# A change to a kernel

A Trainium2 kernel in raw Bass. Each change is traced through the code before it is run; then its result is given, and at the end why.

## The inputs

The reference program's inputs, by name, type and shape:

~~~text
x: float32 [6250, 128]
src: int32 [100000]
dst: int32 [100000]
edge_attr_16: float32 [100000, 16]
edge_attr_64: float32 [100000, 64]
edge_type_16: int32 [100000]
edge_weight: float32 [100000]
node_vec: float32 [6250]
L0_gnn_W_rel: float32 [3, 16, 128, 128]
L0_gnn_b_rel: float32 [3, 128]
L0_gnn_W_loop: float32 [3, 128, 128]
L0_gnn_W_gat: float32 [3, 128, 128]
L0_gnn_attn_l: float32 [3, 4, 32]
L0_gnn_attn_r: float32 [3, 4, 32]
L0_gnn_b_gat: float32 [3, 128]
L0_gnn_W_fuse: float32 [256, 128]
L0_gnn_b_fuse: float32 [128]
L0_gnn_W_gate: float32 [129, 128]
L0_gnn_b_gate: float32 [128]
L1_gnn_W1: float32 [128, 128]
L1_gnn_b1: float32 [128]
L1_gnn_g1: float32 [128]
L1_gnn_bt1: float32 [128]
L1_gnn_We1: float32 [256, 128]
L1_gnn_be1: float32 [128]
L1_gnn_We2: float32 [128, 1]
L1_gnn_be2: float32 [1]
L1_gnn_Wn1: float32 [128, 128]
L1_gnn_bn1: float32 [128]
L1_gnn_Wn2: float32 [128, 1]
L1_gnn_bn2: float32 [1]
L1_gnn_Wg: float32 [256, 128]
L1_gnn_bg: float32 [128]
L1_gnn_g2: float32 [128]
L1_gnn_bt2: float32 [128]
L2_gnn_W_lin: float32 [128, 128]
L2_gnn_W_edge: float32 [128, 16]
L2_gnn_att_src: float32 [1, 4, 32]
L2_gnn_att_dst: float32 [1, 4, 32]
L2_gnn_att_edge: float32 [1, 4, 32]
L2_gnn_bias: float32 [128]
L2_gnn_ln_gamma: float32 [128]
L2_gnn_ln_beta: float32 [128]
L3_gnn_Wt: float32 [1, 64]
L3_gnn_bt: float32 [64]
L3_gnn_Wq1: float32 [128, 128]
L3_gnn_bq1: float32 [128]
L3_gnn_Wk1: float32 [128, 128]
L3_gnn_bk1: float32 [128]
L3_gnn_Wv1: float32 [128, 128]
L3_gnn_bv1: float32 [128]
L3_gnn_We1: float32 [128, 128]
L3_gnn_Wskip1: float32 [128, 128]
L3_gnn_bskip1: float32 [128]
L3_gnn_Wq2: float32 [128, 128]
L3_gnn_bq2: float32 [128]
L3_gnn_Wk2: float32 [128, 128]
L3_gnn_bk2: float32 [128]
L3_gnn_Wv2: float32 [128, 128]
L3_gnn_bv2: float32 [128]
L3_gnn_We2: float32 [128, 128]
L3_gnn_Wskip2: float32 [128, 128]
L3_gnn_bskip2: float32 [128]
~~~

## The kernel

This version passes the check below. Parts that the changes do not touch are left out, as marked.

~~~python
from contextlib import ExitStack
import concourse.bass as bass
from concourse import mybir
F32 = mybir.dt.float32
BF16 = mybir.dt.bfloat16
I32 = mybir.dt.int32
U32 = mybir.dt.uint32
ALU = mybir.AluOpType
ACT = mybir.ActivationFunctionType
AX = mybir.AxisListType.X
P = 128
NODES, EDGES, D = 6250, 100000, 128
RELS, HEADS, DH = 16, 4, 32
# ... lines 14 to 23 left out
GPS = 4
ST = GPS * GT
NGROUPS = (EDGES + NBINS * (GE - 1)) // GE
NSUPER = -(-NGROUPS // GPS)
NGROUPS = NSUPER * GPS
# ... lines 29 to 31 left out
RING = 4
# ... lines 33 to 63 left out
def park(engine):
    engine.nop(nofuse=True)
# ... lines 66 to 69 left out
def bins_of(t):
    return bass.ds(t * NB, NB)
# ... lines 72 to 79 left out
class Pass:
# ... lines 81 to 96 left out
    def gathers_before(self, slots=RING):
        before = list(self.g.seen)
        for u in range(NSUPER):
# ... lines 100 to 152 left out
def attention_sources(g, name, inp, w_z, flip_w, w_src, w_dst, layer=None):
    a, nc = g.a, g.nc
    rel = layer is not None
    with Pass(g, name) as p:
# ... lines 157 to 181 left out
        with nc.Block() as block:
            @block.sync
            def _(sp):
# ... lines 185 to 196 left out
                def step(t):
                    if not rel:
                        sp.wait_ge(rows_ready, t + 1)
                        park(sp)
                        sp.dma_start(tab[:, bins_of(t), :], zrow[:, :, :]).then_inc(rows_out, 16)
                        return
                    for j in range(NB):
                        at = bass.ds(t * NB + j, 1)
                        sp.wait_ge(even_kept, t * NB + j + 1)
                        park(sp)
# ... lines 207 to 209 left out
                        park(sp)
# ... lines 211 to 412 left out
def gated_sources(g):
    a, nc = g.a, g.nc
    with Pass(g, "source1") as p:
# ... lines 416 to 427 left out
        with nc.Block() as block:
            @block.sync
            def _(sp):
# ... lines 431 to 441 left out
                def step(t):
                    sp.wait_ge(rows_ready, t + 1)
                    park(sp)
                    sp.wait_ge(a_kept, t + 1)
                    park(sp)
# ... lines 447 to 617 left out
def conv_sources(g, k, inp):
    a, nc = g.a, g.nc
    with Pass(g, f"source3{k}") as p:
# ... lines 621 to 628 left out
        with nc.Block() as block:
            @block.sync
            def _(sp):
# ... lines 632 to 635 left out
                def step(t):
                    sp.wait_ge(rows_ready, t + 1)
                    park(sp)
# ... lines 639 to 679 left out
                    v.tensor_tensor(g.acc[:, bins_of(t), 0:D], bank_tiles(g, 0), over_bins(b["skip"]), ALU.add
                                    ).then_inc(taken, 1)
                    d.end(PER)
                steps(v, NSTEPS, step)
def conv_close(g, last):
    nc = g.nc
    with Pass(g, f"close3{int(last)}") as p:
        y, square, stat = p.buffer("y"), p.buffer("square"), p.buffer("stat", (P, 4, NB))
        denom = p.buffer("denom", (P, NB, HEADS))
        chain, variance_ready, deviation_ready = (p.semaphore("chain"), p.semaphore("variance_ready"),
                                                  p.semaphore("deviation_ready"))
        written = p.semaphore("result_written")
        PER = ATTENDED_LINKS + (3 + NORM_LINKS if last else 1)
        with nc.Block() as block:
            if last:
                @block.scalar
                def _(act):
                    steps(act, NSTEPS, lambda t: deviation(act, stat, variance_ready, t + 1, deviation_ready))
                @block.sync
                def _(sp):
                    sp.wait_ge(chain, NSTEPS * PER)
                    full = (NBINS - 1) * P
                    sp.dma_start(g.out[0:full, :].rearrange("(b p) c -> p b c", p=P), g.x[:, 0:NBINS - 1, :]
                                 ).then_inc(written, 16)
                    sp.dma_start(g.out[full:NODES, :], g.x[0:LAST, NBINS - 1, :]).then_inc(written, 16)
                    sp.wait_ge(written, 32)
            @block.vector
            def _(v):
                def step(t):
                    d = Chain(v, chain, t * PER)
                    attended(v, d, g, t, y, denom)
                    skip = g.acc[:, bins_of(t), 0:D]
                    if last:
                        d.link(v.tensor_tensor(y[:, :, :], y[:, :, :], skip, ALU.add))
                        d.link(v.tensor_tensor(y[:, :, :], y[:, :, :], g.x[:, bins_of(t), :], ALU.add))
                        normalise(v, d, y, square, stat, variance_ready, deviation_ready, t + 1)
                        d.link(v.tensor_scalar(g.x[:, bins_of(t), :], y[:, :, :], 1.0, None, ALU.mult))
                    else:
                        d.link(v.tensor_tensor(g.h[:, bins_of(t), :], y[:, :, :], skip, ALU.add))
                    d.end(PER)
                steps(v, NSTEPS, step)
def superblocks(engine, step):
    def full(q, s):
        n, m = s + 2, s + 1
        step((q + n // RING, n % RING), (q + m // RING, m % RING), (q, s))
    step((0, 0), None, None)
    step((0, 1), (0, 0), None)
    for s in range(RING):
        full(0, s)
    with engine.Fori(1, (NSUPER - 2) // RING) as q:
        for s in range(RING):
            full(q, s)
    end = (NSUPER - 2) // RING
    step(None, (end, 1), (end, 0))
    step(None, None, (end, 1))
def superblock_pairs(engine, step):
    step((0, 0), None)
    for s in range(RING):
        step(after((0, s)), (0, s))
    full = (NSUPER - 1) // RING
    with engine.Fori(1, full) as q:
        for s in range(RING):
            step(after((q, s)), (q, s))
    for s in range(NSUPER - 1 - RING * full):
        step(after((full, s)), (full, s))
    step(None, (full, NSUPER - 1 - RING * full))
def number(qs):
    return qs[0] * RING + qs[1]
def after(qs):
    return (qs[0] + (qs[1] + 1) // RING, (qs[1] + 1) % RING)
def tiles_of(u):
    return bass.ds(u * ST, ST)
def load_bin(engine, g, u, k):
    return engine.value_load(g.bin_row[0:1, bass.ds(u * GPS + k, 1)], min_val=0, max_val=NBINS - 1)
def load_bins(engine, g, u):
    return [load_bin(engine, g, u, k) for k in range(GPS)]
def make_onehot(v, g, u, onehot, onehot_made, place1=None):
    place1 = g.place1[:, :] if place1 is None else place1
    v.tensor_tensor(onehot[:, :, :], place1.unsqueeze(1).to_broadcast([P, ST, P]),
                    g.places[:, tiles_of(u)].unsqueeze(2).to_broadcast([P, ST, P]), ALU.is_equal
                    ).then_inc(onehot_made, 1)
def gather_rows(pool, g, table, index, ring, rows, ring_kept, sums_made, gathered):
    R, TURN = len(rows), 2 * RING
    def fetch(u, s):
        pool.tensor_copy(ring[:, s * ST:(s + 1) * ST], index[:, tiles_of(u)]).then_inc(ring_kept, 1)
    def one(q, s, more=True):
        u = q * TURN + s
        hold(pool, sums_made, GPS * (u - R + 1))
        park(pool)
        if more:
            fetch(u + 1, (s + 1) % TURN)
        pool.wait_ge(ring_kept, u + 1)
        park(pool)
        for j in range(ST):
            pool.indirect_dma_start(out=rows[s % R][:, j, :], out_offset=None, in_=table,
                                    in_offset=bass.IndirectOffsetOnAxis(ap=ring[:, s * ST + j:s * ST + j + 1], axis=0)
                                    ).then_inc(gathered[s % R], 16)
    fetch(0, 0)
    for s in range(TURN):
        one(0, s)
    with pool.Fori(1, NSUPER // TURN) as q:
        for s in range(TURN):
            one(q, s)
    left = NSUPER % TURN
    for s in range(left):
        one(NSUPER // TURN, s, more=s < left - 1)
def attention_edges(g, name, table, index, scored_edges=False, conv=None):
    a, nc = g.a, g.nc
    Z = 0 if scored_edges else D
    W = Z + ZW
    A0 = 0 if conv is None and not scored_edges else Z
    ACC0 = D - Z + A0
    with Pass(g, name) as p:
        spare = g.h[:, :, :].rearrange("p b c -> p (b c)")
        rows = [spare[:, s * ST * W:(s + 1) * ST * W].rearrange("p (t c) -> p t c", c=W) for s in range(RING - 1)]
        rows.append(p.buffer("rows3", (P, ST, W))[:, :, :])
        ring = p.buffer("ring", (P, 2 * RING * ST), U32)
        onehot = [p.buffer(f"onehot{s}", (P, ST, P)) for s in range(RING)]
        if conv is None:
            flippedT = [p.buffer(f"onehotT{s}", (P, ST, P), BF16) for s in range(2)]
            narrow = p.buffer("narrow_onehot", (P, ST, P), BF16)
            narrow_made = p.semaphore("narrow_made")
        else:
            room = g.edge_score[:, :, :].rearrange("p t h -> p (t h)")
            flippedT = [p.buffer("onehotT0", (P, ST, P))[:, :, :],
                        room[:, 2 * ST * P:3 * ST * P].rearrange("p (t c) -> p t c", c=P)]
        score = [p.buffer(f"score{s}", (P, ST, HEADS)) for s in range(2)]
        arg, spread = p.buffer("arg", (P, ST, HEADS)), p.buffer("spread", (P, ST, HEADS))
        fresh = [p.buffer(f"fresh{s}", (HEADS, SLOTS_SB + 1), BF16) for s in range(2)]
        top = [p.buffer(f"top{s}", (HEADS, SLOTS_SB)) for s in range(2)]
        fall = p.buffer("fall", (HEADS, 1))
        rate = [p.buffer(f"rate{s}", (P, HEADS)) for s in range(2)]
        factor = p.buffer("factor", (P, HEADS))
        gathered, seen = g.gathered, p.gathers_before()
        (ring_kept, onehot_made, onehot_flipped, flipped_kept, dst_spread, score_made, score_turned, rising_made, top_made,
         fall_made, top_turned, arg_made, weight_made, weight_kept, rate_made, sums_scaled, rows_weighted, sums_made, sums_taken,
         chain, cleared) = (p.semaphore(n) for n in (
             "ring_kept", "onehot_made", "onehot_flipped", "flipped_kept", "dst_spread", "score_made", "score_turned",
             "rising_made", "top_made", "fall_made", "top_turned", "arg_made", "weight_made", "weight_kept", "rate_made", "sums_scaled",
             "rows_weighted", "sums_made", "sums_taken", "chain", "cleared"))
        fresh_in = [p.semaphore(f"fresh_in{s}") for s in range(2)]
        if conv is not None:
            w_e = p.buffer("w_e", (P, D))
            feat = room[:, 0:2 * ST * P].rearrange("p (s c) -> p s c", s=2)
            feat_in = [p.semaphore(f"feat_in{s}") for s in range(2)]
            w_in, half_ready, half_taken = p.semaphore("w_in"), p.semaphore("half_ready"), p.semaphore("half_taken")
        flip_b = g.bank[0]
        narrow_b, dst_b = flip_b[:, 0:512].bitcast(BF16), flip_b[:, 512:512 + 3 * ST * HEADS]
        score_b = g.bank[1]
        top_b, fall_b = g.bank[2][:, 0:ST * HEADS], g.bank[2][:, ST * HEADS:(ST + 1) * HEADS]
        place_b, weight_b = g.bank[2][:, P:2 * P], g.bank[2][:, 2 * P:2 * P + ST * HEADS]
        weight_t = weight_b.rearrange("p (t h) -> p t h", h=HEADS)
        sum_b = [g.bank[2][:, 512:512 + W - A0], g.bank[3][:, 512:512 + W - A0], g.bank[3][:, 0:W - A0]]
        def zrows(s):
            return rows[s][:, :, Z:Z + ZW].rearrange("p b (h z) -> p b h z", h=HEADS)
        def loads(n):
            return 16 * (n[0] * (RING // 2) + (n[1] // 2 + 1))
        with nc.Block() as block:
            @block.gpsimd
            def _(pool):
                gather_rows(pool, g, table, index, ring, rows, ring_kept, sums_made, gathered)
            @block.sync
            def _(sp):
                if conv is not None:
                    sp.dma_start(w_e[:, :], a[f"L3_gnn_We{conv}"]).then_inc(w_in, 16)
                def load(q, s):
                    u = q * 2 + s
                    if conv is not None:
                        hold(sp, half_ready, 2 * (u - 1))
                        park(sp)
                        sp.dma_start(feat[:, s, :], g.edge_feat[:, bass.ds(u * (ST * P), ST * P)]
                                     ).then_inc(feat_in[s], 16)
                    hold(sp, top_made, u - 1)
                    park(sp)
                    sp.dma_start(fresh[s][:, :], g.fresh_d[bass.ds(u * SLOTS_SB, SLOTS_SB + 1)].partition_broadcast(HEADS)
                                 ).then_inc(fresh_in[s], 16)
                load(0, 0)
                load(0, 1)
                with sp.Fori(1, NSUPER // 2) as q:
                    load(q, 0)
                    load(q, 1)
            @block.tensor
            def _(pe):
                if conv is not None:
                    pe.wait_ge(w_in, 16)
                def flip_onehot(n):
                    u, s = number(n), n[1]
                    hold(pe, flipped_kept, u)
                    if conv is None:
# ... lines 869 to 871 left out
                    else:
                        pe.wait_ge(onehot_made, u + 1)
                        hold(pe, half_taken, 2 * u)
                        for j in range(ST):
                            ins = pe.transpose(flip_b[:, j * P:(j + 1) * P], onehot[s][:, j, :], g.ident[:, :])
                    ins.then_inc(onehot_flipped, 1)
                def spread_dst(n, bins):
                    u, s = number(n), n[1] % 2
                    pe.wait_ge(flipped_kept, u + 1)
                    hold(pe, score_made, u)
                    for j in range(ST):
                        ins = pe.matmul(dst_b[:, j * 3 * HEADS:(j + 1) * 3 * HEADS], flippedT[s][:, j, :],
                                        dst_parts(g)[:, bass.ds(bins[j // GT], 1), 0:3 * HEADS]
                                        .rearrange("p b c -> p (b c)"), start=True, stop=True)
                    ins.then_inc(dst_spread, 1)
                def spread_half(n, half, bins):
                    u, s = number(n), n[1] % 2
# ... lines 889 to 892 left out
                    for j in range(ST // 2):
                        tile = half * (ST // 2) + j
                        pe.matmul(flip_b[:, j * P:(j + 1) * P], flippedT[s][:, tile, :],
                                  g.dst[:, bass.ds(bins[tile // GT], 1), :].rearrange("p b c -> p (b c)"),
# ... lines 897 to 900 left out
                def turn_scores(n):
                    u, s = number(n), n[1] % 2
# ... lines 903 to 907 left out
                def turn_top(m):
                    u, s = number(m), m[1] % 2
                    pe.wait_ge(fall_made, u + 1)
                    hold(pe, arg_made, u)
                    hold(pe, rate_made, u)
                    park(pe)
                    for j in range(ST):
                        pe.transpose(top_b[:, j * HEADS:(j + 1) * HEADS], top[s][:, j * P:(j + 1) * P],
                                     g.ident[0:HEADS, 0:HEADS])
                    pe.matmul(fall_b, fall[:, 0:1].to_broadcast([HEADS, P]), g.ident[0:HEADS, 0:HEADS],
                              start=True, stop=True).then_inc(top_turned, 1)
                def sum_group(o, k):
                    u, s = number(o), o[1]
                    if k == 0:
                        pe.wait_ge(rows_weighted, u + 1)
                        pe.wait_ge(weight_kept, u + 1)
                        hold(pe, sums_taken, GPS * u)
                    if k == 3:
                        pe.wait_ge(sums_taken, GPS * u + 1)
                    for j in range(k * GT, (k + 1) * GT):
                        ins = pe.matmul(sum_b[k % 3], onehot[s][:, j, :], rows[s][:, j, A0:W],
                                        start=j == k * GT, stop=j == (k + 1) * GT - 1)
                    ins.then_inc(sums_made, 1)
                def step(n, m, o):
                    bins = []
                    if o:
                        for k in range(GPS - 1):
                            sum_group(o, k)
                    if n:
                        flip_onehot(n)
                        bins += [load_bin(pe, g, number(n), k) for k in range(GPS)]
                    if o:
                        sum_group(o, 3)
                    if n and conv is None:
                        spread_dst(n, bins)
                    if n and conv is not None:
                        spread_half(n, 0, bins)
                    if m:
                        turn_top(m)
                    if n and conv is not None:
                        spread_half(n, 1, bins)
                    if n:
                        turn_scores(n)
                superblocks(pe, step)
            @block.scalar
            def _(act):
                def narrow_ahead(n):
                    act.wait_ge(onehot_made, number(n) + 1)
                    hold(act, onehot_flipped, number(n))
                    act.activation(narrow[:, :, :].rearrange("p t c -> p (t c)"),
                                   onehot[n[1]][:, :, :].rearrange("p t c -> p (t c)"), ACT.Copy
                                   ).then_inc(narrow_made, 1)
                def step(n, m, o):
                    if n:
                        u, s = number(n), n[1] % 2
                        act.wait_ge(onehot_flipped, u + 1)
                        if conv is None:
                            hold(act, dst_spread, u - 1)
                        else:
                            hold(act, half_ready, 2 * (u - 1))
                        act.activation(flippedT[s][:, :, :].rearrange("p t c -> p (t c)"),
                                       narrow_b[:, :] if conv is None else flip_b[:, :], ACT.Copy).then_inc(flipped_kept, 1)
                    if m:
                        u, s = number(m), m[1]
                        act.wait_ge(top_turned, u + 1)
                        hold(act, sums_scaled, u - 1)
                        act.activation(rate[s % 2][:, :], fall_b, ACT.Exp).then_inc(rate_made, 1)
                        act.wait_ge(arg_made, u + 1)
                        hold(act, rows_weighted, u)
                        act.activation(weight_b, arg[:, :, :].rearrange("p t h -> p (t h)"), ACT.Exp).then_inc(weight_made, 1)
                        act.activation(zrows(s)[:, :, :, DH], arg[:, :, :], ACT.Exp).then_inc(weight_kept, 1)
                    if n and conv is None:
                        narrow_ahead(after(n))
                if conv is None:
                    narrow_ahead((0, 0))
                superblocks(act, step)
            @block.vector
            def _(v):
                v.memset(top[1][:, :], 0.0).then_inc(cleared, 1)
                v.tensor_copy(place_b, g.place1[:, :]).then_inc(cleared, 1)
                v.wait_ge(cleared, 2)
                LA = 3 if scored_edges else 2
                LB = 0
                LC = 1
                def onehot_ahead(n):
                    hold(v, sums_made, GPS * (number(n) - RING + 1))
                    make_onehot(v, g, number(n), onehot[n[1]], onehot_made, place_b)
                def convolve_half(n, half, c):
                    u, s = number(n), n[1]
                    if half == 0:
                        v.wait_ge(gathered[s], seen[s] + 16 * ST * (n[0] + 1))
                    tiles = slice(half * (ST // 2), (half + 1) * (ST // 2))
                    v.wait_ge(half_ready, 2 * u + half + 1)
                    e = flip_b[:, 512:1024].rearrange("p (t c) -> p t c", c=D)
                    qd = flip_b[:, 0:512].rearrange("p (t c) -> p t c", c=D)
                    kr = rows[s][:, tiles, 0:D]
                    zr = zrows(s)[:, tiles, :, 0:DH]
                    v.tensor_tensor(zr, zr, e.rearrange("p t (h c) -> p t h c", h=HEADS), ALU.add)
                    c.link(v.tensor_tensor(kr, kr, e, ALU.add))
                    v.tensor_tensor(kr, kr, qd, ALU.mult).then_inc(half_taken, 1)
                def scan_up(m):
                    u, s = number(m), m[1] % 2
                    v.wait_ge(score_turned, u + 1)
                    v.wait_ge(fresh_in[s], loads(m))
                    v.tensor_tensor_scan(score_b[0:HEADS, :], fresh[s][:, 0:SLOTS_SB], score_b[0:HEADS, :],
                                         top[1 - s][:, SLOTS_SB - 1:SLOTS_SB], ALU.add, ALU.max).then_inc(rising_made, 1)
                def scan_down(m):
                    u, s = number(m), m[1] % 2
                    hold(v, top_turned, u - 1)
                    v.wait_ge(rising_made, u + 1)
                    v.tensor_tensor_scan(top[s][:, ::-1], fresh[s][:, SLOTS_SB:0:-1], score_b[0:HEADS, ::-1], -BIG,
                                         ALU.add, ALU.max).then_inc(top_made, 1)
                def find_fall(m):
                    u, s = number(m), m[1] % 2
                    v.wait_ge(top_made, u + 1)
                    hold(v, top_turned, u)
                    v.tensor_scalar(fall[:, :], top[1 - s][:, SLOTS_SB - 1:SLOTS_SB], top[s][:, 0:1], 0.0,
                                    ALU.subtract, ALU.min).then_inc(fall_made, 1)
                def subtract_top(m):
                    u, s = number(m), m[1]
                    v.wait_ge(rate_made, u + 1)
                    hold(v, weight_kept, u)
                    v.tensor_tensor(arg[:, :, :].rearrange("p t h -> p (t h)"),
                                    score[s % 2][:, :, :].rearrange("p t h -> p (t h)"), top_b, ALU.subtract
                                    ).then_inc(arg_made, 1)
                def make_score(n, c):
                    u, s = number(n), n[1]
                    sc = score[s % 2][:, :, :]
                    if conv is not None:
                        v.wait_ge(half_taken, 2 * u + 2)
                        v.tensor_reduce(sc, rows[s][:, :, 0:D].rearrange("p t (h c) -> p t h c", h=HEADS), AX, ALU.add
                                        ).then_inc(score_made, 1)
                        return
                    v.wait_ge(gathered[s], seen[s] + 16 * ST * (n[0] + 1))
                    v.wait_ge(dst_spread, u + 1)
                    c.link(v.tensor_reduce(spread[:, :, :].rearrange("p t h -> p (t h)"),
                                           dst_b.rearrange("p (b k) -> p b k", k=3), AX, ALU.add))
                    c.link(v.tensor_tensor(sc, zrows(s)[:, :, :, DH], spread[:, :, :], ALU.add))
                    if scored_edges:
                        c.link(v.tensor_tensor(sc, sc, g.edge_score[:, tiles_of(u), :], ALU.add))
                    v.scalar_tensor_tensor(sc, sc, 0.2, sc, ALU.mult, ALU.max).then_inc(score_made, 1)
                def weigh_rows(m):
                    u, s = number(m), m[1]
                    v.wait_ge(weight_made, u + 1)
                    zr = zrows(s)[:, :, :, 0:DH]
                    v.tensor_tensor(zr, zr, weight_t.unsqueeze(3).to_broadcast([P, ST, HEADS, DH]), ALU.mult
                                    ).then_inc(rows_weighted, 1)
                def scale_sums(o, c, bins):
                    u, s = number(o), o[1] % 2
                    az = g.acc[:, bass.ds(bins[0], 1), D:D + ZW].rearrange("p b (h z) -> p (b h) z", h=HEADS)
                    v.wait_ge(rate_made, u + 1)
                    c.link(v.scalar_tensor_tensor(factor[:, :], rate[s][:, :], g.hot[:, bass.ds(u, 1)],
                                                  g.cold[:, bass.ds(u, 1)].to_broadcast([P, HEADS]), ALU.mult, ALU.add))
                    hold(v, sums_taken, GPS * u)
                    v.tensor_tensor(az, az, factor[:, :].unsqueeze(2).to_broadcast([P, HEADS, HZ]), ALU.mult
                                    ).then_inc(sums_scaled, 1)
                def add_sums(o, k, bins):
                    u = number(o)
                    v.wait_ge(sums_made, GPS * u + k + 1)
                    if k == 0:
                        v.wait_ge(sums_scaled, u + 1)
                    hold(v, sums_taken, GPS * u + k)
                    part = g.acc[:, bass.ds(bins[k], 1), ACC0:D + ZW].rearrange("p b c -> p (b c)")
                    v.tensor_tensor(part, part, sum_b[k % 3], ALU.add).then_inc(sums_taken, 1)
                def step(n, m, o):
                    if o is None:
                        start = LA if m else 0
                    else:
                        start = 2 * LA + LB + number(o) * (LA + LB + LC)
                        if m is None:
                            start -= LA
                    c = Chain(v, chain, start)
                    if m:
                        scan_up(m)
                    if o:
                        bins = load_bins(v, g, number(o))
                        scale_sums(o, c, bins)
                        add_sums(o, 0, bins)
                    if m:
                        scan_down(m)
                    if o:
                        add_sums(o, 1, bins)
                    if m:
                        find_fall(m)
                    if o:
                        add_sums(o, 2, bins)
                    if n and conv is not None:
                        convolve_half(n, 0, c)
                    if m and conv is not None:
                        subtract_top(m)
                    if o and conv is not None:
                        add_sums(o, 3, bins)
                    if m and conv is not None:
                        weigh_rows(m)
                    if n and conv is not None:
                        onehot_ahead(after(n))
                        convolve_half(n, 1, c)
                    if n:
                        make_score(n, c)
                    if conv is None:
                        if m:
                            subtract_top(m)
                        if o:
                            add_sums(o, 3, bins)
                        if m:
                            weigh_rows(m)
                        if n:
                            onehot_ahead(after(n))
                    assert c.n == (LA if n else 0) + (LB if m else 0) + (LC if o else 0)
                onehot_ahead((0, 0))
                superblocks(v, step)
def plain_sums(g):
    return g.acc[:, :, :].rearrange("p b c -> p (b c)")[:, 0:NBINS * D].rearrange("p (b c) -> p b c", c=D)
def gated_edges(g):
    a, nc = g.a, g.nc
    W = 2 * D + 1
    with Pass(g, "edges1") as p:
        ring = p.buffer("ring", (P, 2 * RING * ST), U32)
        sums = plain_sums(g)
        spare = g.acc[:, :, :].rearrange("p b c -> p (b c)")[:, NBINS * D:]
        rows = [spare[:, s * ST * W:(s + 1) * ST * W].rearrange("p (t c) -> p t c", c=W) for s in range(RING - 1)]
        rows.append(p.buffer("rows3", (P, ST, W))[:, :, :])
        onehot = [p.buffer(f"onehot{s}", (P, ST, P)) for s in range(RING)]
        flippedT = p.buffer("onehotT", (P, ST, P))
        we2, be2 = p.buffer("we2", (P, D)), p.buffer("be2", (P, 1))
        dot, gate = p.buffer("dot", (P, ST)), p.buffer("gate", (P, ST))
        wt, bt = p.buffer("wt", (P, 64)), p.buffer("bt", (P, 64))
        feat = [p.buffer(f"feat{s}", (P, ST, P)) for s in range(2)]
        rel, half_pi = p.buffer("rel", (P, ST)), p.buffer("half_pi", (P, 1))
        room = g.edge_score[:, :, :].rearrange("p t h -> p (t h)")
        featT = room[:, 0:2 * ST * P].rearrange("p (s c) -> p s c", s=2)
        turns, angle = (room[:, at:at + ST * 64].rearrange("p (t k) -> p t k", t=ST)
                        for at in (2 * ST * P, 2 * ST * P + ST * 64))
        gathered, seen = g.gathered, p.gathers_before()
        message_in = [p.semaphore(f"message_in{s}") for s in range(2)]
        feat_out = [p.semaphore(f"feat_out{s}") for s in range(2)]
        (ring_kept, onehot_made, onehot_flipped, flipped_kept, dst_spread, dot_made, gate_made, rows_weighted,
         sums_made, sums_taken, chain, loaded, angle_made, cos_made, feat_flipped, featT_kept) = (
             p.semaphore(n) for n in (
                 "ring_kept", "onehot_made", "onehot_flipped", "flipped_kept", "dst_spread", "dot_made", "gate_made",
                 "rows_weighted", "sums_made", "sums_taken", "chain", "weights_in", "angle_made", "cos_made",
                 "feat_flipped", "featT_kept"))
        flip_b, dst_b, feat_b, sum_b = g.bank[0], g.bank[1], g.bank[2], [g.bank[3][:, 0:D], g.bank[3][:, 512:512 + D]]
        rec = g.rec.rearrange("(t p) r -> p t r", p=P)
        with nc.Block() as block:
            @block.gpsimd
            def _(pool):
                gather_rows(pool, g, g.table1, g.src_idx, ring, rows, ring_kept,
                            sums_made, gathered)
            @block.sync
            def _(sp):
                load_row(sp, we2, a["L1_gnn_We2"].rearrange("k o -> (o k)"), loaded)
                load_row(sp, be2, a["L1_gnn_be2"], loaded)
                load_row(sp, wt, a["L3_gnn_Wt"].rearrange("o k -> (o k)"), loaded)
                load_row(sp, bt, a["L3_gnn_bt"], loaded)
                def load(q, s):
                    u = q * 2 + s
                    hold(sp, feat_flipped, u - 1)
                    park(sp)
                    sp.dma_start(feat[s][:, :, 64:128], rec[:, bass.ds(u * ST, ST), 0:64]).then_inc(message_in[s], 16)
                def store(q, s):
                    u = q * 2 + s
                    sp.wait_ge(featT_kept, u + 1)
                    park(sp)
                    sp.dma_start(g.edge_feat[:, bass.ds(u * (ST * P), ST * P)], featT[:, s, :]
                                 ).then_inc(feat_out[s], 16)
                load(0, 0)
                load(0, 1)
                store(0, 0)
                with sp.Fori(0, NSUPER // 2 - 1) as q:
                    load(q + 1, 0)
                    store(q, 1)
                    load(q + 1, 1)
                    store(q + 1, 0)
                store(NSUPER // 2 - 1, 1)
                for s in range(2):
                    sp.wait_ge(feat_out[s], 16 * NSUPER // 2)
            @block.tensor
            def _(pe):
                def step(n, o):
                    if n:
                        u, s = number(n), n[1] % 2
                        bins = [load_bin(pe, g, u, 0)]
                        pe.wait_ge(onehot_made, u + 1)
                        hold(pe, flipped_kept, u)
                        for j in range(ST):
                            ins = pe.transpose(flip_b[:, j * P:(j + 1) * P], onehot[n[1]][:, j, :], g.ident[:, :])
                        ins.then_inc(onehot_flipped, 1)
                        bins.append(load_bin(pe, g, u, 1))
                    if o:
                        sum_group(o, 0)
                    if n:
                        bins.append(load_bin(pe, g, u, 2))
                    if o:
                        sum_group(o, 1)
                    if n:
                        bins.append(load_bin(pe, g, u, 3))
                    if n:
                        pe.wait_ge(flipped_kept, u + 1)
                        hold(pe, dot_made, u)
                        for j in range(ST):
                            ins = pe.matmul(dst_b[:, j * P:(j + 1) * P], flippedT[:, j, :],
                                            g.dst[:, bass.ds(bins[j // GT], 1), :].rearrange("p b c -> p (b c)"),
# ... lines 1211 to 1223 left out
                def sum_group(o, k):
                    u, s = number(o), o[1]
                    if k == 0:
                        pe.wait_ge(rows_weighted, u + 1)
                    hold(pe, sums_taken, GPS * u + k - 1)
                    for j in range(k * GT, (k + 1) * GT):
                        ins = pe.matmul(sum_b[k % 2], onehot[s][:, j, :], rows[s][:, j, 0:D],
# ... lines 1231 to 1234 left out
            def _(act):
                act.wait_ge(loaded, 64)
                act.wait_ge(chain, 1)
                def step(n, o):
                    if not n:
                        return
                    u, s = number(n), n[1] % 2
# ... lines 1242 to 1257 left out
            def _(v):
# ... lines 1259 to 1263 left out
                def ahead(n):
                    hold(v, sums_made, GPS * (number(n) - RING + 1))
                    make_onehot(v, g, number(n), onehot[n[1]], onehot_made)
                def take(o, k, bins):
                    u = number(o)
                    v.wait_ge(sums_made, GPS * u + k + 1)
                    acc = sums[:, bass.ds(bins[k], 1), :].rearrange("p b c -> p (b c)")
                    v.tensor_tensor(acc, acc, sum_b[k % 2], ALU.add).then_inc(sums_taken, 1)
                    v.wait_ge(sums_taken, GPS * u + k + 1)
                def step(n, o):
                    if o:
                        u, s = number(o), o[1]
# ... lines 1276 to 1279 left out
                        bins = load_bins(v, g, u)
                    if n:
                        u, s = number(n), n[1]
# ... lines 1283 to 1285 left out
                        c.link(v.tensor_tensor(rel[:, :], rows[s][:, :, 2 * D], g.rel_t[:, tiles_of(u)],
# ... lines 1287 to 1291 left out
                    if o:
                        take(o, 0, bins)
                    if n:
                        c.link(v.tensor_scalar(turns[:, :, :], angle[:, :, :], 1.0 / TWO_PI, 12582912.0, ALU.mult,
                                               ALU.add))
                        c.link(v.tensor_scalar(turns[:, :, :], turns[:, :, :], 12582912.0, None, ALU.subtract))
                        c.link(v.scalar_tensor_tensor(angle[:, :, :], turns[:, :, :], -C1, angle[:, :, :], ALU.mult,
                                                      ALU.add))
                    if o:
                        take(o, 1, bins)
                    if n:
                        c.link(v.scalar_tensor_tensor(angle[:, :, :], turns[:, :, :], -C2, angle[:, :, :], ALU.mult,
# ... lines 1304 to 1309 left out
                    if o:
                        take(o, 2, bins)
# ... lines 1312 to 1316 left out
                    if o:
                        take(o, 3, bins)
                    if n:
                        ahead(after(n))
# ... lines 1321 to 1325 left out
def program(nc, a, out):
    ctx = ExitStack()
    with ctx:
# ... lines 1329 to 1336 left out
        bank = [ctx.enter_context(nc.psum_tensor(f"bank{i}", [P, 1024], F32)) for i in range(4)]
# ... lines 1338 to 1340 left out
        first_d = dram("first_d", [NSUPER])
# ... lines 1342 to 1352 left out
        before = sb("before", [P, P])
# ... lines 1354 to 1364 left out
        hot, cold = sb("hot", [P, NSUPER]), sb("cold", [P, NSUPER])
# ... lines 1366 to 1403 left out
        with ExitStack() as ph:
# ... lines 1405 to 1419 left out
            gnum = tb("gnum", [110, GPS])
            gcmp = tb("gcmp", [110, GPS, NBINS])
            gbin, gbin_i = tb("gbin", [110, GPS]), tb("gbin_i", [110, GPS], I32)
            gnum_i = tb("gnum_i", [110, GPS], I32)
# ... lines 1424 to 1443 left out
            def make_hot(v, k, s, T):
                at = bass.ds(k * CH, T)
# ... lines 1446 to 1450 left out
            with nc.Block() as block:
# ... lines 1452 to 1479 left out
                def _(pool):
                    pool.iota(gnum_i[:, :], [[1, GPS]], base=0, channel_multiplier=GPS).then_inc(gnum_made, 1)
# ... lines 1482 to 1489 left out
                def _(v):
# ... lines 1491 to 1526 left out
                    c.link(v.tensor_tensor(gcmp[:, :, :], last[0:110, :].unsqueeze(1).to_broadcast([110, GPS, NBINS]),
                                           gnum[:, :].unsqueeze(2).to_broadcast([110, GPS, NBINS]), ALU.is_le))
# ... lines 1529 to 1584 left out
            with nc.Block() as block:
                @block.sync
                def _(sp):
                    def load(k, q, s, T, _):
                        at = k * CH
                        hold(sp, rows_read, k - 1)
                        sp.dma_start(dst_row[s][:, 0:T, :].rearrange("p t c -> p (t c)"),
                                     dst_rows[bass.ds(at * P, T * P)].partition_broadcast(P)).then_inc(row_in[s], 16)
                        hold(sp, attrs_packed, (k - 1) * 2)
                        if T == CH:
                            for tile, c, name in ((a64, 64, "edge_attr_64"), (a16, 16, "edge_attr_16")):
                                v = a[name][0:HEAD, :].rearrange("(p t) c -> p (t c)", p=P)
                                sp.dma_start(tile[s], v[:, bass.ds(at * c, CH * c)]).then_inc(attrs_in[s], 16)
# ... lines 1598 to 1644 left out
                def _(v):
# ... lines 1646 to 1649 left out
                    def rank_chunk(k, q, s, T, T_next):
                        c = Chain(v, chain, k * LINKS)
                        at = bass.ds(k * CH, T)
                        v.wait_ge(row_in[s], q * 16 + 16)
                        for t in range(T):
                            ins = v.scalar_tensor_tensor(same[:, t, :], dst_row[s][:, t, :],
                                                         dst_f[:, bass.ds(k * CH + t, 1)], earlier[:, :],
# ... lines 1657 to 1685 left out
                def _(pool):
                    def scatter(k, q, s, T, _):
# ... lines 1688 to 1690 left out
                        park(pool)
                        n = P if T == CH else EDGES - HEAD
                        for j in range(T):
                            pool.indirect_dma_start(
                                out=rec, out_offset=bass.IndirectOffsetOnAxis(ap=slots[s][0:n, j:j + 1], axis=0),
# ... lines 1696 to 1699 left out
        with ExitStack() as ph:
# ... lines 1701 to 1714 left out
            with nc.Block() as block:
                @block.sync
                def _(sp):
                    sp.dma_start(w_edge[:, :], a["L2_gnn_W_edge"]).then_inc(weights_in, 16)
                    sp.dma_start(att_e[:, :], a["L2_gnn_att_edge"].rearrange("a h c -> (h c) a")).then_inc(weights_in, 16)
                    def load(q, s):
                        k = q * 2 + s
                        hold(sp, taken, k - 1)
                        sp.dma_start(buf[:, s, :].rearrange("p (t r) -> p t r", t=CT),
                                     rv[:, bass.ds(k * CT, CT), :]).then_inc(records_in[s], 16)
# ... lines 1725 to 1738 left out
                def _(v):
# ... lines 1740 to 1747 left out
                    def take(q, s):
                        k = q * 2 + s
                        r = buf[:, s, :].rearrange("p (t r) -> p t r", r=REC)
                        at = bass.ds(k * CT, CT)
# ... lines 1752 to 1760 left out
                        park(v)
# ... lines 1762 to 1767 left out
        with ExitStack() as ph:
# ... lines 1769 to 1771 left out
            key, key_before = tb("key", [NSUPER, SLOTS_SB]), tb("key_before", [NSUPER, SLOTS_SB])
            bins, bins_before = tb("bins", [NSUPER, GPS], I32), tb("bins_before", [NSUPER, GPS], I32)
            new, new_bin = tb("new", [NSUPER, SLOTS_SB]), tb("new_bin", [NSUPER, GPS])
            starts = tb("starts", [NSUPER, SLOTS_SB], BF16)
            first, firsts = tb("first", [NSUPER, 1]), tb("firsts", [P, NSUPER])
# ... lines 1777 to 1781 left out
            with nc.Block() as block:
                @block.sync
                def _(sp):
# ... lines 1785 to 1787 left out
                    sp.dma_start(bins[:, :], bins_d[1:NGROUPS + 1].bitcast(I32).rearrange("(p g) -> p g", p=NSUPER)
                                 ).then_inc(keys_in, 16)
                    sp.dma_start(bins_before[:, :], bins_d[0:NGROUPS].bitcast(I32).rearrange("(p g) -> p g", p=NSUPER)
# ... lines 1791 to 1797 left out
                    sp.dma_start(key[:, :], key_d[1:1 + SLOTS].rearrange("(u s) -> u s", u=NSUPER)).then_inc(keys_in, 16)
                    sp.dma_start(key_before[:, :], key_d[0:SLOTS].rearrange("(u s) -> u s", u=NSUPER)).then_inc(keys_in, 16)
                    sp.wait_ge(starts_made, 1)
                    sp.dma_start(fresh_d[0:SLOTS].rearrange("(u s) -> u s", u=NSUPER), starts[:, :]).then_inc(starts_out, 16)
# ... lines 1802 to 1819 left out
                def _(v):
# ... lines 1821 to 1825 left out
                    c.link(v.tensor_tensor(new_bin[:, :], bins[:, :], bins_before[:, :], ALU.not_equal))
                    at = new[:, :].rearrange("p (k q) -> p k q", k=GPS)[:, :, 0]
# ... lines 1828 to 1858 left out
        attention_edges(g, "edges31", table3, src_idx, conv=1)
        conv_close(g, last=False)
        conv_sources(g, 2, h)
        attention_edges(g, "edges32", table3, src_idx, conv=2)
# ... lines 1863 to 1885 left out
~~~

## The check

Each version is built for the chip and then run in the instruction-level simulator with its race detector on. The run must end, and the outputs must be finite and agree with the reference within bounds. A version can fail by a data race, a semaphore race, a deadlock, NaN or inf, wrong values, a read of memory that it has not written, or a refusal by the build. The simulator fills memory that was never written with NaN and refuses most reads of bytes that still belong to an earlier tile.

## Change 1, to the kernel above

~~~diff
--- before.py
+++ after.py
@@ -760,29 +760,29 @@
                     ).then_inc(onehot_made, 1)
 def gather_rows(pool, g, table, index, ring, rows, ring_kept, sums_made, gathered):
     R, TURN = len(rows), 2 * RING
-    def fetch(u, s):
-        pool.tensor_copy(ring[:, s * ST:(s + 1) * ST], index[:, tiles_of(u)]).then_inc(ring_kept, 1)
-    def one(q, s, more=True):
+    def fetch(q, turns=TURN):
+        pool.tensor_copy(ring[:, 0:turns * ST], index[:, bass.ds(q * (TURN * ST), turns * ST)]).then_inc(ring_kept, 1)
+        pool.wait_ge(ring_kept, q + 1)
+    def one(q, s):
         u = q * TURN + s
         hold(pool, sums_made, GPS * (u - R + 1))
-        park(pool)
-        if more:
-            fetch(u + 1, (s + 1) % TURN)
-        pool.wait_ge(ring_kept, u + 1)
         park(pool)
         for j in range(ST):
             pool.indirect_dma_start(out=rows[s % R][:, j, :], out_offset=None, in_=table,
                                     in_offset=bass.IndirectOffsetOnAxis(ap=ring[:, s * ST + j:s * ST + j + 1], axis=0)
                                     ).then_inc(gathered[s % R], 16)
-    fetch(0, 0)
+    fetch(0)
     for s in range(TURN):
         one(0, s)
     with pool.Fori(1, NSUPER // TURN) as q:
+        fetch(q)
         for s in range(TURN):
             one(q, s)
     left = NSUPER % TURN
+    if left:
+        fetch(NSUPER // TURN, left)
     for s in range(left):
-        one(NSUPER // TURN, s, more=s < left - 1)
+        one(NSUPER // TURN, s)
 def attention_edges(g, name, table, index, scored_edges=False, conv=None):
     a, nc = g.a, g.nc
     Z = 0 if scored_edges else D
~~~

### Trace

1. The diff by hunk, all in `gather_rows`, called by both `attention_edges` and `gated_edges`.
   - `fetch` now copies a whole turn: `ring[:, 0:turns * ST]` from `index[:, bass.ds(q * (TURN * ST), turns * ST)]`. It increments `ring_kept` by 1 per turn and waits for `q + 1` itself.
   - `one` loses `more`, the fetch-ahead, `pool.wait_ge(ring_kept, u + 1)` and one `park`. The `hold` on `sums_made`, one `park` and the gathers stay.
   - Calls: `fetch(0)` before the first turn, `fetch(q)` at the head of each loop trip, and `fetch(NSUPER // TURN, left)` before the tail.

2. The sizes. The buffers `gnum` and `gcmp` have 110 rows of `GPS` group numbers, which fits NSUPER = 110. `flip_b` has 1024 columns and takes `ST` transposes of 128, so ST = 8. RING = 4, TURN = 8, R = 4 (three views plus `rows3`), GPS = 4. `ring` is `(P, 2 * RING * ST)`, which is 64 columns: 8 slots of 8. NSUPER // TURN = 13 and left = 6.

3. Bounds of the new copy. Turn 0 reads index columns 0 to 63, turn 1 reads 64 to 127, turn 12 reads 768 to 831. The tail starts at 13 * 64 = 832 and reads 48 columns, to 879. Total columns are 110 * 8 = 880, the same extent that the old copy reached through `tiles_of(109)`. The destination is at most 64 columns. The operands are the same two SBUF tensors as before, so legality on GpSimd is unchanged. This closes.

4. Does the `ring_kept` count match? `fetch(0)` raises it to 1 and waits for 1. The loop trip q = 1 raises it to 2 and waits for 2; q = 12 raises it to 13 and waits for 13; the tail raises it to 14 and waits for 13 + 1 = 14. Only the pool waits on it or raises it in the printed lines. Each wait needs all increments so far, so no other increment can stand in. No deadlock and no ambiguous wait arises here.

5. Is an index read before it is written? For superblock u = 8q + s the gather reads `ring[:, s * ST + j:...]`. The turn's copy wrote columns 0 to 63 and the wait completes before any gather of the turn issues. In the tail, slots 0 to 5 are written and s runs 0 to 5. The read after write is ordered.

6. Now the other direction: are the earlier readers of `ring` finished when a new copy overwrites it? In the old code, `one(q, s)` first did `hold(pool, sums_made, GPS * (u - R + 1))` and then fetched u + 1 into slot (u + 1) % 8. That slot was last read by the gather of u - 7. The hold meant that the sums through superblock u - 4 were made. The sums of a superblock follow its weighted rows, and those follow the `gathered` wait on Vector (`make_score`, `convolve_half`), so its gathers had landed. Since u - 7 is older than u - 4, the old overwrite was ordered.

7. The new code, first turn. `one(0, 0)` to `one(0, 3)` have u - R + 1 at most 0 and need nothing. `one(0, 4)` holds for `sums_made` 4, `one(0, 5)` for 8, `one(0, 6)` for 12 and `one(0, 7)` for 16. The value 16 says that superblocks 0 to 3 have been summed. The pool then issues the eight gathers of superblock 7, which read ring columns 56 to 63.

8. The next pool instruction is `fetch(1)`: a `tensor_copy` to columns 0 to 63. Between the last gather of superblock 7 and this copy there is no `hold`, no wait on `gathered[3]` and no wait on `sums_made`. The wait in `fetch` stands after the copy and covers only the copy's own completion. Slots 0 to 3 are covered by the 16. Slots 4 to 7, columns 32 to 63, belong to superblocks 4 to 7, whose gathers have no completion that the pool has waited for. The hold that would cover superblock 4 is in `one(1, 0)`: 4 * (8 - 4 + 1) = 20, and it comes after the overwrite.

9. Could the pool's own program order close this, since gathers and copy are issued from the same engine? An indirect DMA finishes asynchronously; its offsets are read by descriptor generation on Q7 cores. The Trainium skill, "GPSIMD Engine Reference", states that consecutive Pool instructions are not a barrier between the cores: a core starts instruction N+1 when its share of N is done, and a wait on the producer's semaphore is needed. The copy writes all 128 partitions on all eight cores, while the gather reads offsets that lie in all 128 partitions. Issue order is therefore no proof that the offsets have been read. The Trainium skill's "DMA: Bandwidth & Descriptors" gives the completion semaphore as the ordering an author has, and none is waited on here.

10. Could some indirect wait order it? The pool's waits are only `ring_kept` and `sums_made`. `ring_kept` rises on copies, not on gathers. `sums_made` at 16 covers superblocks 0 to 3 only. Superblock 7 can never be covered at that point, because its gathers are issued immediately before. The overlap exists on every schedule.

11. A middle trip and the tail. Before `fetch(7)` the last hold is u = 55: 4 * 52 = 208, superblocks through 51; gathers 52 to 55 stay open against slots 4 to 7. Before the tail, u = 103 holds 400, through superblock 99; gathers 100 to 103 are open, and the 48-column copy overwrites slots 4 and 5 of them (superblocks 100 and 101). The same gap returns in each turn.

12. The removed `park` and `ring_kept` wait in `one`: for s > 0 the copy was already awaited at the head of the turn, and the `park` after the `hold` still stands between the waits and the gathers. The `rows` reuse is still guarded by the same hold. These places close.

13. Weighing. Counts, bounds and the read after write hold. The write of `ring` columns 32 to 63 against the offset reads of the four latest superblocks has no ordering, from `fetch(1)` on, in every edge pass. If the reads happened late, wrong rows would also be gathered, but an unordered access is met first. The remaining doubt is whether the offset read is counted as complete at issue on the pool. The forecast is a data race on `ring`.

Verdict before the run: it fails with a data race (chance of passing: 14 in 100).

### Result

The version failed with a data race.

~~~text
RaceCondition: Single-core race (core 0)
WRITE(edges00_ring) without proper synchronization with prior op READ(edges00_ring) that updates gathered1_59 to 144, but this WRITE only waited on gathered1_59 >= 128.
Prior Instruction I-2493 :  PL DMACopy out=[dt.float32@h_set+2080:[[6272, 128], [1, 260]]] in=[dt.float32@table0_set:[[260, 100352], [1, 260]], dt.uint32@edges00_ring_set+40:[[64, 128], [1, 1]], R[Pool_last_index_2491]] queue=qPoolDynamic mode=Copy oob_is_err=True cce_op=AluOpType.bypass single_packet=False ant_dge_precooked=False  update:S[gathered1_59]+=16
Current Instruction I-2572 :  PL TensorCopy out=[dt.uint32@edges00_ring_set:[[64, 128], [1, 64]]] in=[dt.uint32@rel_idx_set:R[Pool_tmp_2577][[880, 128], [1, 64]]]  update:S[edges00_ring_kept]++1
Prior Instruction Traceback:
  File 
~~~

## Trying a fix

Step 8 found this fault. Offset +40 is slot 5, and 144 on `gathered1_59` is superblock 5's first gather; 128 ended superblock 1. Superblock 4 was covered: `weigh_rows` for 3 follows `make_score` for 4. Each later copy needs full `gathered` counts; `sums_made` would deadlock.

~~~diff
--- before.py
+++ after.py
@@ -759,9 +759,14 @@
                     g.places[:, tiles_of(u)].unsqueeze(2).to_broadcast([P, ST, P]), ALU.is_equal
                     ).then_inc(onehot_made, 1)
-def gather_rows(pool, g, table, index, ring, rows, ring_kept, sums_made, gathered):
+def gather_rows(pool, g, table, index, ring, rows, ring_kept, sums_made, gathered, seen):
     R, TURN = len(rows), 2 * RING
     def fetch(q, turns=TURN):
         pool.tensor_copy(ring[:, 0:turns * ST], index[:, bass.ds(q * (TURN * ST), turns * ST)]).then_inc(ring_kept, 1)
         pool.wait_ge(ring_kept, q + 1)
+    def refill(q, turns=TURN):
+        for s in range(R):
+            pool.wait_ge(gathered[s], seen[s] + 16 * ST * (TURN // R) * q)
+            park(pool)
+        fetch(q, turns)
     def one(q, s):
         u = q * TURN + s
@@ -776,10 +781,10 @@
         one(0, s)
     with pool.Fori(1, NSUPER // TURN) as q:
-        fetch(q)
+        refill(q)
         for s in range(TURN):
             one(q, s)
     left = NSUPER % TURN
     if left:
-        fetch(NSUPER // TURN, left)
+        refill(NSUPER // TURN, left)
     for s in range(left):
         one(NSUPER // TURN, s)
@@ -838,5 +843,5 @@
             @block.gpsimd
             def _(pool):
-                gather_rows(pool, g, table, index, ring, rows, ring_kept, sums_made, gathered)
+                gather_rows(pool, g, table, index, ring, rows, ring_kept, sums_made, gathered, seen)
             @block.sync
             def _(sp):
@@ -1154,5 +1159,5 @@
             def _(pool):
                 gather_rows(pool, g, g.table1, g.src_idx, ring, rows, ring_kept,
-                            sums_made, gathered)
+                            sums_made, gathered, seen)
             @block.sync
             def _(sp):
~~~

Each turn adds two superblocks per semaphore, so 256 * q above `seen[s]` counts exactly the gathers issued before the copy, in the loop and in the tail. These waits depend only on DMAs already issued, so they add no deadlock, and no buffer grows. The risk is the carried base `seen` between passes, or register arithmetic in the new waits; `make_score` already uses the same form. Passing is likely. Chance of passing: 90 in 100.

The patched version passed the check.

The run confirms the cure in the simulator, not on a chip: `refill` waits for the previous turn's gathers before each copy. It keeps one copy per turn but gives up overlapping the copy with the last gathers.

"Each later copy needs full `gathered` counts; `sums_made` would deadlock" is too broad: in `attention_edges`, `sums_made` ≥ 4 × (8q − 2) + 1 covers them without deadlock; 4 × 8q would deadlock. `gathered[0]` was already covered there. The tail copy overwrites slots 0 to 5 only, so it does not need the waits on `gathered[2]` and `gathered[3]` either.

## Why change 1 failed

The rule comes from the message: a write must be ordered after every earlier read of the same bytes, and a gather's offset read stays open after its issue; a wait for its `gathered` increment, directly or through another engine, closes it, and here there was none. Before the change, the `hold` in `one` stood ahead of each one-slot copy that reused a slot and covered that slot's last reader.

A chip may be exposed too (inferred, not run): the Trainium skill, "GPSIMD Engine Reference", says that consecutive Pool instructions are no barrier between cores and that a pair of Q7 cores generates the descriptors. Other cores could overwrite their partitions' offsets before the pair has used them, most closely for superblock 7, issued just before the copy.

The trace in hindsight. Step 8 decided it: no wait for the latest gathers stands between them and `fetch(1)`.

False: step 8, "Slots 4 to 7 ... no completion that the pool has waited for", and step 10, "covers superblocks 0 to 3 only". In `attention_edges`, `sum_group` with k = 3 waits `sums_taken` ≥ 4 × 3 + 1 = 13, and Vector reaches that add only after its wait for superblock 4's gathers, so only slots 5 to 7 are open. Step 8's "The hold that would cover superblock 4 is in `one(1, 0)`" is false too: the hold for 16 in `one(0, 7)` already covers it.

Likewise step 11, "52 to 55 stay open" (53 to 55), "gathers 100 to 103 are open" (101 to 103) and "superblocks 100 and 101" (101 alone of those overwritten), and step 13, "`ring` columns 32 to 63" (40 to 63) and "four latest" (three).

The result settles step 13's doubt: the race detector does not count the offset read as complete at issue.

To carry over. When copies into single slots are merged into one copy, list every slot that it overwrites and check that the waits before it, followed through the other engines' in-order waits, cover the last reads of each slot.
